# A change to a kernel

A Trainium2 kernel in raw Bass. Each change is traced through the code before it is run; then its result is given, and at the end why.

## The inputs

From the reference program:

~~~python
kernel_name = 'mk_sandwich_d1_jaxref_r2_a9e720'
_drawn_inputs = setup_inputs
def setup_inputs(seed: int=0):
    np.random.seed(seed)
    _w = jnp.asarray
    def _L0_attn_setup():
        import jax, jax.numpy as jnp
        import numpy as np
        H = 16
        W = 128
        NEG = -1000000000.0
        key = jax.random.key(seed)
        k1, k2 = jax.random.split(key)
        x = jax.random.normal(k1, (4, 2048, 512), dtype=jnp.float32)
        w_qkv = jax.random.normal(k2, (512, 1536), dtype=jnp.float32) * 0.02
        return {'x': x, 'w_qkv': w_qkv}
    _L0_attn_in = _L0_attn_setup()
    def _L0_ffn_setup():
        import jax, jax.numpy as jnp
        import numpy as np
        B, S, H, F, E = (8, 1024, 512, 2048, 8)
        INIT_LAMBDA = 0.2
        key = jax.random.key(seed)
        ks = jax.random.split(key, 12)
        std = 0.02
        return {'hidden_states': jax.random.normal(ks[0], (B, S, H), jnp.float32), 'gate_w1': jax.random.normal(ks[1], (H, H), jnp.float32) * 0.01, 'gate_b1': jnp.zeros((H,), jnp.float32), 'gate_w2': jax.random.normal(ks[2], (E, H), jnp.float32) * 0.01, 'gate_b2': jnp.full((E,), INIT_LAMBDA, jnp.float32), 'W1': jax.random.normal(ks[3], (F, H), jnp.float32) * std, 'b1': jax.random.normal(ks[4], (F,), jnp.float32) * std, 'W2': jax.random.normal(ks[5], (H, F), jnp.float32) * std, 'b2': jax.random.normal(ks[6], (H,), jnp.float32) * std, 'TW1': jax.random.normal(ks[7], (E, F, H), jnp.float32) * std, 'Tb1': jax.random.normal(ks[8], (E, F), jnp.float32) * std, 'TW2': jax.random.normal(ks[9], (E, H, F), jnp.float32) * std, 'Tb2': jax.random.normal(ks[10], (E, H), jnp.float32) * std}
    _L0_ffn_in = _L0_ffn_setup()
    _d = {'L0_attn_x': _L0_attn_in['x'], 'L0_attn_w_qkv': _L0_attn_in['w_qkv'], 'L0_ffn_gate_w1': _L0_ffn_in['gate_w1'], 'L0_ffn_gate_b1': _L0_ffn_in['gate_b1'], 'L0_ffn_gate_w2': _L0_ffn_in['gate_w2'], 'L0_ffn_gate_b2': _L0_ffn_in['gate_b2'], 'L0_ffn_W1': _L0_ffn_in['W1'], 'L0_ffn_b1': _L0_ffn_in['b1'], 'L0_ffn_W2': _L0_ffn_in['W2'], 'L0_ffn_b2': _L0_ffn_in['b2'], 'L0_ffn_TW1': _L0_ffn_in['TW1'], 'L0_ffn_Tb1': _L0_ffn_in['Tb1'], 'L0_ffn_TW2': _L0_ffn_in['TW2'], 'L0_ffn_Tb2': _L0_ffn_in['Tb2']}
    _x0 = _d['L0_attn_x']
    _d['L0_attn_x'] = jax.random.normal(jax.random.fold_in(jax.random.key(seed), 1), (4, 2048, 512), dtype=_x0.dtype)
    del _x0
    return _d
def setup_inputs(seed=0):
    import zlib
    import numpy as np
    out = dict(_drawn_inputs(seed))
    spreads = {'L0_ffn_gate_b1': (0.0, 0.737), 'L0_ffn_gate_b2': (0.20000000298023224, 0.2)}
    factors = {'L0_ffn_gate_w1': 3.548, 'L0_ffn_Tb1': 4.153, 'L0_ffn_Tb2': 2.72}
    for name, (base, spread) in spreads.items():
        noise = np.random.default_rng([zlib.crc32(name.encode()), seed]).standard_normal(out[name].shape)
        drawn = base * np.exp(spread * noise) if base else spread * noise
        out[name] = jnp.asarray(drawn.astype(out[name].dtype))
    for name, factor in factors.items():
        out[name] = (out[name] * factor).astype(out[name].dtype)
    return out
~~~

## The kernel

This version passes the check below. Parts that the changes do not touch are left out, as marked.

~~~python
from contextlib import ExitStack
import concourse.bass as bass
from concourse import mybir
ALU = mybir.AluOpType
ACT = mybir.ActivationFunctionType
AX_X = mybir.AxisListType.X
F32 = mybir.dt.float32
F32R = mybir.dt.float32r
P = 128
D = 512
HEADS = 16
E = D // HEADS
WIN = 128
BATCH, SEQ = 4, 2048
TOKENS = BATCH * SEQ
CH = 512
TILES = CH // P
CHUNKS = TOKENS // CH
# ... lines 19 to 22 left out
FF = 2048
EXPERTS = 8
# ... lines 25 to 34 left out
def attention_programs(nc, ident, eps, power, unused, x, w_qkv, qk_dram, v_dram, o_dram):
    KD = D // P
    PAIRS = CHUNKS // 2
# ... lines 38 to 46 left out
    AHEAD, LAG = 3, 2
# ... lines 48 to 50 left out
    FRONT = AHEAD * UNITS // GROUPS
    PIECES = (0, P, D, 2 * D, 3 * D)
    with ExitStack() as ctx:
# ... lines 54 to 165 left out
        def sync(sp, along):
# ... lines 167 to 223 left out
            for T in range(STEPS + LAG):
                if T == 2:
                    for s in range(SLOTS):
                        sp.wait_ge(qk_stored[s], 16 * (1 + CHUNKS * QKG // SLOTS))
# ... lines 228 to 241 left out
                if there(T + AHEAD - 1):
                    row(T + AHEAD - 1)
                if T == 0:
                    sp.wait_ge(v_done, TILES * (CHUNKS + 1))
# ... lines 246 to 252 left out
        def gpsimd(pool, along):
# ... lines 254 to 275 left out
            def parts(m):
# ... lines 277 to 280 left out
            def first_two(g, i):
                m = 2 * g + i
                lo, hi = span(m % W)
                p = parts(m)
# ... lines 285 to 287 left out
                add = pool.tensor_tensor(total[:, g % 2, i], p[0], p[1], ALU.add)
                add.then_inc(part_summed if len(p) > 2 else summed, 1)
            def third(g, i):
                m = 2 * g + i
                lo, hi = span(m % W)
                p = parts(m)
                if len(p) > 2:
                    pool.wait_ge(exp_done, QH * (m - m % W + hi))
                    pool.wait_ge(part_summed, threes(m))
                    pool.tensor_tensor(total[:, g % 2, i], total[:, g % 2, i], p[2], ALU.add).then_inc(summed, 1)
# ... lines 298 to 385 left out
        def vector(dve, along):
# ... lines 387 to 469 left out
            for g in range(GROUPS):
                for y in range(FRONT * g, FRONT * (g + 1)):
                    reduce(y // UNITS, y % UNITS)
                if g < QKG:
                    qk_group(CHUNKS - 1, g)
# ... lines 475 to 478 left out
            for T in range(STEPS + LAG):
                if there(T + AHEAD):
                    for s in range(3):
                        reduce(T + AHEAD, s)
                if there(T + AHEAD - 1):
                    copy_rows(T + AHEAD - 1)
                if there(T + AHEAD):
                    for s in range(3, UNITS):
                        reduce(T + AHEAD, s)
# ... lines 488 to 490 left out
        def tensor(pe, along):
            pe.sem_inc(turned, KD)
            pe.wait_ge(front_const, 4)
            def turn_block(c, p, k):
                pe.wait_ge(xn_done, c + 1)
                pe.wait_ge(xt_lo_done, KD * c + k + 1)
                for t in range(TILES):
                    mm = pe.transpose(turn[k % 2][:, t * P:(t + 1) * P], xn[:, t, k * P:(k + 1) * P], ident[:, :])
                mm.then_inc(turned, 1)
            def product(out, terms):
                for n, (lhs, rhs) in enumerate(terms):
                    mm = pe.matmul(out, lhs, rhs, start=(n == 0), stop=(n == len(terms) - 1))
                return mm
# ... lines 504 to 548 left out
            def keys(g, x):
# ... lines 550 to 559 left out
                else:
                    pe.wait_ge(v_done, TILES * CHUNKS + x + 1)
                pe.matmul(ps_keys[x % TRIO][:, 0:(hi - lo) * WIN], k_st[0:STACK + 1, h, w * WIN:(w + 1) * WIN],
                          q_st[0:STACK + 1, h, lo * WIN:hi * WIN], start=True, stop=True).then_inc(keys_done, 1)
            def turn_max(g):
                pe.wait_ge(reduced, UNITS * (g + 1))
                turned = g - AHEAD - LAG + 1
# ... lines 567 to 570 left out
            def values(g):
# ... lines 572 to 579 left out
                else:
                    pe.wait_ge(v_done, TILES * (CHUNKS + 1))
# ... lines 582 to 591 left out
            def sums(g):
                for i in range(2):
                    pe.wait_ge(summed, 2 * g + i + 1)
                    for h in range(QH):
                        mm = pe.matmul(ps_out[h * E:(h + 1) * E, 2, :], ones[:, i, :], total[:, g % 2, i, h, :],
                                       start=(i == 0), stop=(i == 1), skip_group_check=True)
                mm.then_inc(pv_done, 1)
            def turn_out(g):
                pe.wait_ge(out_copied, g + 1)
                pe.wait_ge(rows_done, min(g + LAG + AHEAD, STEPS))
# ... lines 602 to 607 left out
            def scores(T, units):
                if there(T + AHEAD):
                    for s in units:
                        score(T + AHEAD, s)
# ... lines 612 to 616 left out
            for k in range(KD):
                for t in range(TILES):
                    mm = pe.transpose(opening[k][:, t * P:(t + 1) * P], xn[:, t, k * P:(k + 1) * P], ident[:, :])
                mm.then_inc(turned, 1)
            pe.wait_ge(w_lo_done, 1)
            for k in range(KD):
# ... lines 623 to 625 left out
                mm = pe.matmul(acc[0][:, :], w_lo[:, k, 0:P], xt_hi[:, 0, k, :], start=False, stop=(k == KD - 1))
            mm.then_inc(acc_done, 1)
            for g in range(1, GROUPS):
                if g in (1, QUADS, 2 * QUADS):
                    pe.wait_ge(w_lo_done, (0, 1, QUADS, 2 * QUADS).index(g) + 1)
# ... lines 631 to 639 left out
            for g in range(GROUPS):
                group(CHUNKS - 1, 1, g)
# ... lines 642 to 647 left out
            for T in range(STEPS + LAG):
# ... lines 649 to 657 left out
                if there(T + AHEAD - 1):
                    turn_max(T + AHEAD - 1)
# ... lines 660 to 673 left out
def mix_plan(units):
    first, last, blocks, closing = [], [], [], []
    for b, j0, nj in units:
        for q in range(SEQ // CH):
            first.append(len(blocks))
            blocks += [FF // P * b + j0 + jj for jj in range(nj)]
            last.append(len(blocks) - 1)
            closing.append(j0 + nj == FF // P)
    freed = {n: s for s, n in enumerate(blocks)}
    total = BATCH * FF // P
    upto, done, spare = [], {}, 4.0
    m = EXPERTS * units[0][2]
    for s in range(len(blocks)):
        cost = 0.8 + (3.4 if s - 1 in last and closing[last.index(s - 1)] else 0.0)
        spare = min(spare + 5.44 - cost, 6.0)
        ops = 0
        while spare > 1.5 and ops < (4 if s < 2 else 3) and m < EXPERTS * total:
            n = m // EXPERTS
            if m % EXPERTS == EXPERTS - 1 and n >= W_RING and freed[n - W_RING] > s:
                break
            m += 1
            ops += 1
            spare -= (1.55 if blocks[s] >= FF // P else 1.75) + (0 if m % EXPERTS else 1.25)
            if m % EXPERTS == 0:
                done[n] = s
        upto.append(m)
    return first, last, blocks, freed, upto, done
def half_loader(mix_rows, ring, ring_loaded, start):
    def load(eng, h):
        k, part = divmod(h, EXPERTS + 1)
        half, n = divmod(k, start)
        slot = h % (2 * RING)
        eng.dma_start(ring[:, slot, :], mix_rows[n, part][:, half * D:(half + 1) * D]).then_inc(ring_loaded[slot], 16)
    return load
def expert_loader(mix_rows, ring, ring_loaded):
    def load(eng, i):
        n, part = divmod(i, EXPERTS + 1)
        slot = 2 * (i % RING)
        eng.dma_start(ring[:, slot:slot + 2, :].rearrange("p w d -> p (w d)"),
                      mix_rows[n % (FF // P), part]).then_inc(ring_loaded[slot], 16)
    return load
def gate_ffn_programs(nc, ident, eps, power, unused, front, ends, x, gate_w1, gate_b1, gate_w2, gate_b2, o_dram, b1, b2, tb1, tb2, mix_rows,
                      x1_dram, yh_dram, yl_dram, mb2_dram, out):
    KD = D // P
    BLOCKS = FF // P
# ... lines 719 to 724 stand in the diff
    steps = [(r, s - first[r]) for r in range(len(runs)) for s in range(first[r], last[r] + 1)]
    STEPS, RUNS = len(steps), len(runs)
    START = units[0][2]
    LAST = RUNS - 1
    LATE = PER * (BATCH - 1)
    HALF_TILES = TILES // 2
    EARLY = 3
    PAIRS = QUADS * TOKENS // (2 * WIN)
    UNITS = 2 * QH
    att, x_in, c_x1, c_y, w_in = (front[n] for n in ("att", "x_in", "c_x1", "c_y", "w_in"))
    c_stats, c_moments, c_std, c_rstd, c_shift = (front[n] for n in ("c_stats", "c_moments", "c_std", "c_rstd", "c_shift"))
    c_b1 = front["c_b1"]
    def batch_of(r):
        return units[runs[r][0]][0]
    def chunk_of(r):
        return PER * batch_of(r) + runs[r][1]
    def opens(r):
        return units[runs[r][0]][1] == 0
    def closes(r):
        b, j0, nj = units[runs[r][0]]
        return j0 + nj == BLOCKS
# ... lines 746 to 751 left out
    def mix_order(n, e, half):
        return EXPERTS * (START * half + n) + e if n < START else 2 * EXPERTS * n + 2 * e + half
    def half_order(n, half):
        return START * half + n if n < START else 2 * n + half
    def there(c):
        return 0 <= c < CHUNKS
    def y_slot(q):
        return (q + PER // 2) % PER
    with ExitStack() as ctx:
# ... lines 761 to 766 left out
        w2g = sb("w2g", [P, KD, EXPERTS], F32)
        gate_bias = sb("gate_bias", [EXPERTS, 1], F32)
        gate_sum = sb("gate_sum", [P, KD, CHUNKS], F32)
        mb1 = sb("mb1", [P, BATCH, BLOCKS], F32)
        b1_sb = sb("b1", [P, BLOCKS], F32)
        b_sum = sb("b_sum", [P, KD, BATCH], F32)
        g = sb("g", [EXPERTS, BATCH], F32)
        g_cols = sb("g_cols", [P, BATCH, EXPERTS], F32)
# ... lines 775 to 779 left out
        ring = sb("ring", [P, 2 * RING, D], F32)
# ... lines 781 to 789 left out
        wb_hi = sb("wb_hi", [P, W_RING - START, 2, D], F32R)
        wb_lo = sb("wb_lo", [P, W_RING - START, 2, D], F32R)
        part = sb("part", [P, 2, 2, D], F32)
        wa_hi = sb("wa_hi", [P, START, 2, D], F32R)
        wa_lo = sb("wa_lo", [P, START, 2, D], F32R)
# ... lines 795 to 801 left out
        hid = [psum(f"hid{i}", [P, CH]) for i in range(4)]
        acc = [psum(f"acc{i}", [P, D]) for i in range(TILES)]
        tb1_sb = x1[0:EXPERTS, 1].rearrange("p t d -> p (t d)")
        tb2_sb = x1[0:EXPERTS, 0, 0, :]
        b2_sb = x1[0:BATCH, 0, 1, :]
        g_wide = x1[0:EXPERTS, 0, 2, :].rearrange("p (b n) -> p b n", b=BATCH)
        mb2_rows = x1[0:BATCH, 0, 3, :]
        def w_hi(n):
            slot = n % W_RING
            return wa_hi[:, slot] if slot < START else wb_hi[:, slot - START]
        def w_lo(n):
            slot = n % W_RING
            return wa_lo[:, slot] if slot < START else wb_lo[:, slot - START]
# ... lines 815 to 844 left out
        cols_done = sem("cols_done")
        bias_psum = sem("bias_psum")
        bias_done = sem("bias_done")
        mb2_stored = sem("mb2_stored")
# ... lines 849 to 853 left out
        hid_done = sem("hid_done")
        gelu_done = sem("gelu_done")
# ... lines 856 to 862 left out
        stats_done = sem("stats_done")
        var_done = sem("var_done")
        rstd_done = sem("rstd_done")
        product_done = sem("product_done")
        shift_done = sem("shift_done")
        norm_done = sem("norm_done")
        late_norm_done = sem("late_norm_done")
        end_std_done = sem("end_std_done")
        end_rstd_done = sem("end_rstd_done")
        end_shift_done = sem("end_shift_done")
        end_shifted = sem("end_shifted")
        end_added = sem("end_added")
        added = sem("added")
        end_stored = sem("end_stored")
        out_stored = [sem(f"out_stored{i}") for i in range(PER)]
        load_half = half_loader(mix_rows, ring, ring_loaded, START)
        load_expert = expert_loader(mix_rows, ring, ring_loaded)
        def some(i):
# ... lines 881 to 886 stand in the diff
        def on_scalar(at):
            return at < LATE or at == len(closing) - 2
        def scalar_order(at):
            return min(at, LATE)
        def load_x1(eng, at):
            i = at % 2
            eng.dma_start(x1[:, i], x1_dram[tokens(closing[at]), :].rearrange("(t p) d -> p t d", p=P)).then_inc(x1_loaded[i], 16)
        def end_rows(t0, t1):
            at = chunk_of(LAST) * CH
            return out[at + t0 * P:at + t1 * P, :].rearrange("(t p) d -> p t d", p=P)
        def load_y(eng, b, q):
            rows = slice((PER * b + q) * CH, (PER * b + q + 1) * CH)
            for src, dst in ((yh_dram, y_hi), (yl_dram, y_lo)):
                eng.dma_start(dst[:, y_slot(q)].bitcast(F32),
                              src[:, rows].rearrange("(k p) t -> p k t", p=P)).then_inc(y_loaded[q], 16)
        def landed(c):
            return 16 * sum(2 if i < EARLY else 1 for i in range(c % 2, c + 1, 2))
        def load_rows(sp, dst, src, c, t0, t1, landing):
# ... lines 905 to 921 left out
                    if 0 <= T - first_at < 2:
                        h = 2 * (T - first_at)
                        load_rows(sp, att, o_dram, c, h, h + 2, loaded)
                for c, first_at in enumerate((PAIRS - 22, PAIRS - 20, PAIRS - 7)):
                    if 0 <= T - first_at < 2:
                        h = 2 * (T - first_at)
                        load_rows(sp, x_in, x, c, h, h + 2, x_loaded)
                if PAIRS - 18 <= T < PAIRS - 16:
                    h = 2 * (T - (PAIRS - 18))
                    sp.dma_start(w_in[:, h:h + 2, :], gate_w1[h * P:(h + 2) * P, :].rearrange("(k p) n -> p k n", p=P))\
                      .then_inc(cw_loaded, 16)
                if T == PAIRS - 16:
                    sp.dma_start(c_b1[:, :], gate_b1).then_inc(cw_loaded, 16)
            return step
        def sync(sp):
            def store_yt(c):
                sp.wait_ge(lo_done, KD * (c + 1))
                for dst, half in ((yh_dram, yt_hi), (yl_dram, yt_lo)):
# ... lines 940 to 953 stand in the diff
                    for part in ((0, 1) if e == 0 else (e + 1,)):
                        h = k * LOADS + part
                        if h + 2 * RING < 2 * START * LOADS:
                            load_half(sp, h + 2 * RING)
                        elif h % 2:
                            load_expert(sp, h // 2 + RING)
            def refill(m0, m1):
                for m in range(m0, m1):
                    n, e = divmod(m, EXPERTS)
                    for i in ([n * LOADS + RING] if e == 0 else []) + [n * LOADS + e + 1 + RING]:
                        if i < BATCH * BLOCKS * LOADS:
                            sp.wait_ge(mix_done, mix_order(n, e, 1) + 1)
                            load_expert(sp, i)
            def next_x1(at):
                sp.wait_ge(added, TILES * (at + 1))
                load_x1(sp, at + 2)
            for k in range(-2, CHUNKS):
                if there(k + 5):
                    load(sp, k + 5)
                if there(k + 1):
                    store_yt(k + 1)
                if k == CHUNKS - 6:
                    sp.dma_start(w2g[:, :, :], gate_w2.rearrange("(k p) e -> p k e", p=P)).then_inc(small_loaded, 16)
                    sp.dma_start(gate_bias[:, :], gate_b2).then_inc(small_loaded, 16)
                    for dst, src in ((tb2_sb, tb2), (b1_sb[:, :], b1), (b2_sb, b2[0:BATCH, :]), (tb1_sb, tb1)):
                        sp.dma_start(dst, src).then_inc(bias_loaded, 16)
                    for h in range(2 * RING):
                        load_half(sp, h)
                if k == CHUNKS - 3:
                    for p in range(2):
                        sp.wait_ge(x1_stored[p], 16 * CHUNKS // 2)
                    sp.wait_ge(cw_lo_done, KD)
                    sp.wait_ge(x1_done, TILES * CHUNKS)
                    sp.wait_ge(turned, KD * CHUNKS)
                    for q in range(2):
                        sp.wait_ge(yt_stored[q], 32)
# ... lines 990 to 997 stand in the diff
            sp.wait_ge(yt_stored[1], 64)
            load_y(sp, 0, 3)
            refill_half(3)
            for s in range(STEPS):
                if s == 1:
                    store_mb2(1)
                if s == 4:
                    load_x1(sp, 0)
                    load_x1(sp, 1)
                refill(upto[s - 1] if s else EXPERTS * START, upto[s])
                for run in range(RUNS):
                    if s == last[run] + 2 and opens(run) and runs[run][1] == PER - 1 and batch_of(run) + 1 < BATCH:
                        load_bias(batch_of(run) + 1)
                    if s == last[run] + 4 and closes(run) and closed_before(run) + 2 < len(closing):
                        next_x1(closed_before(run))
            for run in range(RUNS):
                if last[run] + 4 >= STEPS and closes(run) and closed_before(run) + 2 < len(closing):
                    next_x1(closed_before(run))
            for t in range(0, TILES, 2):
                sp.wait_ge(end_added, t + 1)
                sp.dma_start(end_rows(t, t + 1), sums[:, runs[LAST][1], t:t + 1, :]).then_inc(end_stored, 16)
            ahead = closing[-2]
            at = chunk_of(ahead) * CH
            sp.wait_ge(added, TILES * (len(closing) - 1))
            sp.dma_start(out[at + 2 * P:at + CH, :].rearrange("(t p) d -> p t d", p=P), sums[:, runs[ahead][1], 2:TILES])\
              .then_inc(end_stored, 16)
            for q in range(PER):
                sp.wait_ge(out_stored[q], 16 * (BATCH - (q == runs[LAST][1])))
            sp.wait_ge(end_stored, 16 * (TILES + 1))
        def gate_root(pool, c, which):
# ... lines 1028 to 1030 left out
            elif c:
                pool.wait_ge(y_done, c)
            pool.tensor_scalar(c_std[:, which, :], c_moments[:, which, :, 1], EPS, None, ALU.add).then_inc(c_std_done[which], 1)
            pool.wait_ge(c_std_done[which], c + 1)
            pool.tensor_tensor(c_rstd[:, which, :], c_std[:, which, :], power[:, :], ALU.pow).then_inc(c_rstd_done[which], 1)
        def gate_add(pool, c, t):
# ... lines 1037 to 1040 left out
            pool.tensor_tensor(c_x1[:, p, t, :], c_x1[:, p, t, :], x_in[:, p, t, :], ALU.add).then_inc(x1_done, 1)
# ... lines 1042 to 1060 left out
        def gpsimd(pool):
            gate_root(pool, 1, 1)
            for c in range(2, CHUNKS):
                for t in range(TILES):
                    gate_add(pool, c, t)
            def root(at):
                i = at % 2
                pool.wait_ge(stats_done, at + 1)
                pool.tensor_scalar(var[:, i, :], moments[:, i, :, 1], EPS, None, ALU.add).then_inc(var_done, 1)
# ... lines 1070 to 1076 left out
            def add_rows(at, t):
# ... lines 1078 to 1084 left out
                pool.tensor_tensor(rows, rows, x1[:, at % 2, t, :], ALU.add).then_inc(added, 1)
# ... lines 1086 to 1104 left out
        def turn_block(pe, c, k):
# ... lines 1106 to 1109 left out
            elif k == 0:
                pe.wait_ge(ends["reduced"], UNITS * PAIRS)
            elif k == KD - 1:
                pe.wait_ge(ends["norm_done"], PAIRS)
            for t in range(TILES):
                mm = pe.transpose(turn[k][:, t * P:(t + 1) * P], c_y[:, c % 2, t, k * P:(k + 1) * P], ident[:, :])
            mm.then_inc(turned, 1)
        def gate_products(pe, c, m, k):
# ... lines 1118 to 1120 left out
            mm = pe.matmul(c_acc[m][:, :], cw_lo[:, k, cols], yt_hi[:, p, k, :], start=False, stop=(k == KD - 1))
            if k == KD - 1:
                mm.then_inc(gate_done, 1)
        def tensor_along(pe):
            def step(T):
                if T == PAIRS:
                    for k in range(KD - 1):
                        turn_block(pe, 0, k)
                if T == PAIRS + 1:
                    pe.wait_ge(cw_lo_done, KD)
                    pe.wait_ge(ends["exp_done"], UNITS * PAIRS)
                    pe.wait_ge(lo_done, 1)
                    for m in range(KD - 1):
                        gate_products(pe, 0, m, 0)
            return step
        def tensor(pe):
            def gate(c, m):
                pe.wait_ge(relu_done, KD * (c - 1) + m + 1)
                for k in range(KD):
# ... lines 1140 to 1145 stand in the diff
                    pe.wait_ge(small_loaded, 32)
                    pe.wait_ge(lo_done, KD * CHUNKS)
                else:
                    pe.wait_ge(bias_done, biases_by(0))
                pe.wait_ge(sum_done, i + 1)
                for k in range(KD):
                    mm = pe.matmul(hid[3][0:EXPERTS, lo:hi], w2g[:, k, :], b_sum[:, k, lo:hi], start=(k == 0), stop=(k == KD - 1))
                mm.then_inc(g_psum, 1)
            def gate_cols(i):
                lo, hi = some(i)
                for b in range(lo, hi):
                    pe.wait_ge(g_wide_done, b + 1)
# ... lines 1158 to 1172 stand in the diff
                if runs[r][1] == 0:
# ... lines 1174 to 1180 stand in the diff
                if jj == 0 and opens(r):
                    pe.wait_ge(y_loaded[q], 32 * (batch_of(r) + 1))
                for k in range(KD):
                    cols = slice(k * P, (k + 1) * P)
# ... lines 1185 to 1191 stand in the diff
                pe.wait_ge(u_lo_done, s + 1)
                if runs[r][1] == 0:
                    pe.wait_ge(w_lo_done, half_order(n, 1) + 1)
                for t in range(TILES):
                    cols = slice(t * P, (t + 1) * P)
                    if jj == 0:
                        pe.wait_ge(preloaded, TILES * r + t + 1)
                    end = s == last[r]
                    pe.matmul(acc[t][:, :], u_hi[:, s % 3, cols], w_hi(n)[:, 1, :], start=False, stop=False, skip_group_check=True)
                    pe.matmul(acc[t][:, :], u_hi[:, s % 3, cols], w_lo(n)[:, 1, :], start=False, stop=False, skip_group_check=True)
                    pe.matmul(acc[t][:, :], u_lo[:, s % 3, cols], w_hi(n)[:, 1, :], start=False, stop=end,
                              skip_group_check=True).then_inc(used, 1)
            pe.wait_ge(ends["out_copied"], PAIRS)
            gate_products(pe, 0, KD - 1, 0)
            turn_block(pe, 0, KD - 1)
            for k in range(1, KD):
                pe.wait_ge(lo_done, k + 1)
                if k == KD - 1:
                    for j in range(KD):
                        turn_block(pe, 1, j)
                for m in range(KD):
                    gate_products(pe, 0, m, k)
            for k in range(1, CHUNKS - 2):
                gate(k, 0)
                for j in range(KD):
                    turn_block(pe, k + 1, j)
                for m in range(1, KD):
                    gate(k, m)
            gate(CHUNKS - 2, 0)
            for j in range(KD):
                turn_block(pe, CHUNKS - 1, j)
            gate(CHUNKS - 2, 1)
            gate_values(0)
# ... lines 1225 to 1238 stand in the diff
            project(1)
            for s in range(2, STEPS):
                if s + AHEAD < STEPS:
                    hidden(s + AHEAD)
                project(s)
        def take_sqrt(act, c, which):
            act.wait_ge(c_stats_done[which], c + 1)
            act.activation(c_std[:, which, :], c_moments[:, which, :, 1], ACT.Sqrt,
                           bias=eps[:, :]).then_inc(c_std_done[which], 1)
        def attention_tile(act, c, t):
            p = c % 2
            if t == 0:
                act.wait_ge(c_shift_done, c + 1)
                if c >= 2:
                    act.wait_ge(y_done, c - 1)
                    act.wait_ge(x1_stored[p], 16 * (c // 2))
            act.activation(c_x1[:, p, t, :], att[:, p, t, :], ACT.Identity, bias=c_shift[:, t:t + 1],
                           scale=c_rstd[:, 0, t:t + 1]).then_inc(att_done, 1)
# ... lines 1257 to 1280 left out
        def scalar(act):
# ... lines 1282 to 1288 left out
            def gate_values(i):
                lo, hi = some(i)
                act.wait_ge(g_psum, i + 1)
                act.activation(g[:, lo:hi], hid[3][0:EXPERTS, lo:hi], ACT.Identity, bias=gate_bias[:, :], scale=1.0 / SEQ)\
                   .then_inc(g_done, 1)
                act.wait_ge(g_done, i + 1)
                for b in range(lo, hi):
                    act.activation(g_wide[:, b, :], g[:, b:b + 1].to_broadcast([EXPERTS, P]), ACT.Copy).then_inc(g_wide_done, 1)
            def high_half(n, half):
                act.wait_ge(mix_done, mix_order(n, EXPERTS - 1, half) + 1)
                act.activation(w_hi(n)[:, half, :], part[:, n % 2, half, :], ACT.Copy).then_inc(w_hi_done, 1)
            def high_weights(n):
                act.wait_ge(mix_done, mix_order(n, EXPERTS - 1, 1) + 1)
                if n >= W_RING:
                    act.wait_ge(used, TILES * (freed[n - W_RING] + 1))
                act.activation(both_halves(w_hi(n)), both_halves(part[:, n % 2]), ACT.Copy).then_inc(w_hi_done, 2)
            def hidden_block(s):
                act.wait_ge(hid_done, s + 1)
                if s >= 2:
                    act.wait_ge(u_lo_done, s - 1)
                b, j = divmod(blocks[s], BLOCKS)
                act.activation(u[:, s % 2, :], hid[s % 4][:, :], ACT.Gelu_apprx_tanh, bias=mb1[:, b, j:j + 1]).then_inc(gelu_done, 1)
                act.wait_ge(gelu_done, s + 1)
# ... lines 1312 to 1317 left out
            def copy_out(r, t):
                act.wait_ge(used, TILES * last[r] + t + 1)
                if r == 0 and t == 0:
                    act.wait_ge(bias_done, biases_by(1))
                    for p in range(2):
                        act.wait_ge(yt_stored[p], 32 * CHUNKS // 2)
# ... lines 1324 to 1356 left out
                relu(0, m)
            for k in range(1, CHUNKS):
                if k == CHUNKS - 1:
                    high_half(0, 0)
                if there(k + 3):
                    take_sqrt(act, k + 3, 0)
                if there(k):
                    relu(k, 0)
                for j in range(KD):
                    if there(k + 1):
                        high(act, k + 1, j)
                if there(k + 3):
                    attention_tiles(k + 3)
                if there(k):
                    relu(k, 1)
                if there(k + 2):
                    take_sqrt(act, k + 2, 1)
                if k == CHUNKS - 2:
# ... lines 1375 to 1383 stand in the diff
            for t in range(TILES):
                preload(0, t)
            hidden_block(1)
            high_half(0, 1)
            hidden_block(2)
            high_half(1, 1)
            hidden_block(3)
# ... lines 1391 to 1397 stand in the diff
                    hidden_block(s + AHEAD)
                for r in range(RUNS):
                    if s == last[r] and r != LAST:
                        next_run(r)
                for n in ready[len(soon):]:
                    high_weights(n)
                for r in range(RUNS):
                    if s == last[r] + 3 and closes(r) and closed_before(r) < LATE:
                        normalise(r)
            end = closed_before(LAST)
            act.activation(unused[:, :], eps[:, :], ACT.Sqrt)
            normalise(closing[-2])
            act.wait_ge(stats_done, len(closing))
            act.activation(var[:, end % 2, :], moments[:, end % 2, :, 1], ACT.Sqrt, bias=eps[:, :]).then_inc(end_std_done, 1)
            act.wait_ge(end_shift_done, 1)
            act.wait_ge(x1_loaded[end % 2], 16 * (end // 2 + 1))
            for t in range(TILES):
                rows = x1[:, end % 2, t, :]
# ... lines 1416 to 1419 left out
        def stats_tile(dve, c, which, t):
# ... lines 1421 to 1423 left out
            elif t == 0:
# ... lines 1425 to 1427 left out
        def gather_stats(dve, c, which):
            for t in range(TILES):
                dve.wait_ge(chain[which], TILES * c + t + 1)
                mm = dve.bn_aggr(c_moments[:, which, t, :], c_stats[:, which, t, :])
            mm.then_inc(c_stats_done[which], 1)
# ... lines 1433 to 1445 left out
        def make_y(dve, c):
            if c >= 2:
                dve.wait_ge(turned, KD * (c - 1))
            for t in range(TILES):
                mm = dve.tensor_scalar(c_y[:, c % 2, t, :], c_x1[:, c % 2, t, :], c_moments[:, 1, t, 0:1],
                                       c_rstd[:, 1, t:t + 1], ALU.subtract, ALU.mult)
            mm.then_inc(y_done, 1)
# ... lines 1453 to 1479 left out
                    make_shift(dve, 2)
                    for k in range(KD):
                        dve.wait_ge(cw_hi_done, k + 1)
                        dve.tensor_tensor(cw_lo[:, k, :], w_in[:, k, :], cw_hi[:, k, :], ALU.subtract).then_inc(cw_lo_done, 1)
                    low(dve, 0, 0)
                if T == PAIRS:
                    for k in range(1, KD - 1):
                        low(dve, 0, k)
            return step
        def vector(dve):
            def batch_sums(i):
                lo, hi = some(i)
                dve.wait_ge(relu_done, KD * PER * hi)
                dve.tensor_reduce(b_sum[:, :, lo:hi], gate_sum[:, :, PER * lo:PER * hi].rearrange("p k (b c) -> p k b c", b=hi - lo),
                                  AX_X, ALU.add).then_inc(sum_done, 1)
            def gate_cols(i):
                lo, hi = some(i)
                dve.wait_ge(cols_psum, i + 1)
# ... lines 1498 to 1513 stand in the diff
                    base = half_order(n, half) * LOADS
                    base_slot, slot, turns = base % (2 * RING), (base + 1 + e) % (2 * RING), base // (2 * RING) + 1
                    base_sem, slot_sem = base_slot, slot
                else:
                    base_sem, slot_sem, turns = 0, 2 * (1 + e), n + 1
                    base_slot, slot = base_sem + half, slot_sem + half
                if e == 0:
                    dve.wait_ge(ring_loaded[base_sem], 16 * turns)
                dve.wait_ge(ring_loaded[slot_sem], 16 * turns)
                if e == 0:
                    if n >= 2:
                        dve.wait_ge(w_hi_done, half_order(n - 2, 1) + 1)
                    so_far = ring[:, base_slot, :]
                else:
                    dve.wait_ge(mix_done, mix_order(n, e - 1, half) + 1)
                    so_far = part[:, n % 2, half, :]
                dve.scalar_tensor_tensor(out=part[:, n % 2, half, :], in0=ring[:, slot, :],
                                         scalar=g_cols[:, b, e:e + 1], in1=so_far,
                                         op0=ALU.mult, op1=ALU.add).then_inc(mix_done, 1)
            def mix_half(n, half, e0, e1):
                for e in range(e0, e1):
                    mix(n, e, half)
            def mix_both(m):
                n, e = divmod(m, EXPERTS)
                for half in range(2):
                    mix(n, e, half)
            def low_half(n, half):
                dve.wait_ge(w_hi_done, half_order(n, half) + 1)
                dve.tensor_tensor(w_lo(n)[:, half, :], part[:, n % 2, half, :], w_hi(n)[:, half, :], ALU.subtract).then_inc(w_lo_done, 1)
            def low_weights(n):
                dve.wait_ge(w_hi_done, 2 * (n + 1))
                dve.tensor_tensor(both_halves(w_lo(n)), both_halves(part[:, n % 2]), both_halves(w_hi(n)),
# ... lines 1546 to 1549 left out
            def row_stats(r):
# ... lines 1551 to 1557 left out
                for t in range(TILES):
                    dve.wait_ge(stats_chain, TILES * at + t + 1)
                    mm = dve.bn_aggr(moments[:, i, t, :], stats[:, i, t, :])
                mm.then_inc(stats_done, 1)
# ... lines 1562 to 1569 left out
            def end_stats():
# ... lines 1571 to 1574 left out
                for t in range(TILES):
                    dve.wait_ge(stats_chain, TILES * (len(closing) - 1) + t + 1)
                    mm = dve.bn_aggr(moments[:, i, t, :], stats[:, i, t, :])
                mm.then_inc(stats_done, 1)
            def end_tiles():
# ... lines 1580 to 1586 left out
                for t in range(TILES):
                    dve.wait_ge(end_shifted, t + 1)
                    dve.scalar_tensor_tensor(out=sums[:, runs[LAST][1], t, :], in0=acc[t][:, :], scalar=rstd[:, i, t:t + 1],
                                             in1=x1[:, i, t, :], op0=ALU.mult, op1=ALU.add).then_inc(end_added, 1)
# ... lines 1591 to 1597 left out
                low(dve, 1, j)
            take_stats(dve, 3, 0)
            invert(dve, 3, 0)
            make_shift(dve, 3)
            for k in range(1, CHUNKS - 1):
                if there(k + 3):
                    take_stats(dve, k + 3, 0)
                    invert(dve, k + 3, 0)
                    make_shift(dve, k + 3)
                for j in range(KD):
                    if there(k + 1):
                        low(dve, k + 1, j)
                if there(k + 2):
                    take_stats(dve, k + 2, 1)
                    invert(dve, k + 2, 1)
                    make_y(dve, k + 2)
                if k == CHUNKS - 3:
                    batch_sums(0)
# ... lines 1616 to 1646 stand in the diff
                    if s == last[r] + 1 and closes(r):
                        row_stats(r)
                    if s == last[r] + 2 and closes(r) and not on_scalar(closed_before(r)):
# ... lines 1650 to 1656 stand in the diff
                    low_weights(n)
                for m in ops[1:]:
                    mix_both(m)
            end_stats()
            end_tiles()
        return (sync, gpsimd, scalar, vector, tensor), (sync_along, gpsimd_along, scalar_along, vector_along, tensor_along)
def attention_and_mixed_ffn(nc, x, w_qkv, gate_w1, gate_b1, gate_w2, gate_b2, b1, b2, tb1, tb2, mix_rows, out):
    def scratch(name, shape):
        return nc.dram_tensor(name, shape, F32, kind="Internal").ap()
    qk_dram = scratch("qk_scratch", [2, 2, P, QUADS, TOKENS])
    v_dram = scratch("v_scratch", [QUADS, TOKENS, QH * E])
    o_dram = scratch("o_scratch", [TOKENS, D])
    x1_dram = scratch("x1_scratch", [TOKENS, D])
    yh_dram = scratch("yh_scratch", [D, TOKENS])
    yl_dram = scratch("yl_scratch", [D, TOKENS])
    mb2_dram = scratch("mb2_scratch", [BATCH, D])
    ident = nc.alloc_sbuf_tensor("ident", [P, P], F32).ap()
    const = nc.alloc_sbuf_tensor("const", [P, TILES + 2], F32).ap()
# ... lines 1675 to 1699 left out
def kernel(**inputs):
# ... lines 1701 to 1704 left out
    def blocks(w1, w2):
# ... lines 1706 to 1709 left out
    mixed = np.concatenate((blocks(a["W1"], a["W2"])[None], blocks(a["TW1"], a["TW2"])), 0)
# ... lines 1711 to 1732 left out
~~~

## The check

Each version is built for the chip and then run in the instruction-level simulator with its race detector on. The run must end, and the outputs must be finite and agree with the reference within bounds. A version can fail by a data race, a semaphore race, a deadlock, NaN or inf, wrong values, a read of memory that it has not written, or a refusal by the build. The simulator fills memory that was never written with NaN and refuses most reads of bytes that still belong to an earlier tile.

## Change 1, to the kernel above

~~~diff
--- before.py
+++ after.py
@@ -719,6 +719,7 @@
     PER = SEQ // CH
     LOADS = EXPERTS + 1
     AHEAD = 2
+    HEAD = 2
     units = ffn_units()
     first, last, blocks, freed, upto, done = mix_plan(units)
     runs = [(u, q) for u in range(len(units)) for q in range(PER)]
@@ -881,6 +882,10 @@
             return (0, 1) if i == 0 else (1, BATCH)
         def biases_by(i):
             return 2 if i == 0 else 2 + BATCH
+        def bias_rows_by(i):
+            return 1 if i == 0 else biases_by(0) + 1
+        def bias_bank(i):
+            return hid[2] if i == 0 else hid[0]
         def tokens(r):
             return slice(chunk_of(r) * CH, (chunk_of(r) + 1) * CH)
         closing = [r for r in range(RUNS) if closes(r)]
@@ -940,14 +945,14 @@
                     sp.dma_start(dst[:, c * CH:(c + 1) * CH].rearrange("(k p) t -> p k t", p=P),
                                  half[:, c % 2].bitcast(F32)).then_inc(yt_stored[c % 2], 16)
             def load_bias(b):
+                sp.wait_ge(mb2_stored, 16 * (2 if b else 1))
                 if b:
                     sp.wait_ge(preloaded, TILES * opened_by(b - 1))
                 sp.dma_start(bias[:, :], mb2_dram[b:b + 1, :].to_broadcast([P, D])).then_inc(mb2_loaded, 16)
             def store_mb2(i):
                 lo, hi = some(i)
-                sp.wait_ge(bias_done, biases_by(i))
+                sp.wait_ge(bias_done, bias_rows_by(i))
                 sp.dma_start(mb2_dram[lo:hi, :], mb2_rows[0:hi - lo, :]).then_inc(mb2_stored, 16)
-                sp.wait_ge(mb2_stored, 16 * (i + 1))
             def refill_half(k):
                 for e in range(EXPERTS):
                     sp.wait_ge(mix_done, EXPERTS * k + e + 1)
@@ -990,8 +995,8 @@
                         load_y(sp, 0, q)
             refill_half(0)
             store_mb2(0)
+            refill_half(1)
             load_bias(0)
-            refill_half(1)
             sp.wait_ge(yt_stored[0], 64)
             load_y(sp, 0, 2)
             refill_half(2)
@@ -1140,6 +1145,8 @@
                     if m == 0:
                         pe.wait_ge(lo_done, KD * c + k + 1)
                     gate_products(pe, c, m, k)
+                    if c == CHUNKS - 1 and m == 0:
+                        bias_cols(0, k, KD)
             def gate_values(i):
                 lo, hi = some(i)
                 if i == 0:
@@ -1158,15 +1165,21 @@
                     mm = pe.matmul(hid[3][:, 8 + b * EXPERTS:8 + (b + 1) * EXPERTS], g_wide[:, b, :], ident[0:EXPERTS, 0:EXPERTS],
                                    start=True, stop=True, skip_group_check=True)
                 mm.then_inc(cols_psum, 1)
-            def biases(i):
+            def bias_rows(i):
                 lo, hi = some(i)
                 pe.wait_ge(bias_loaded, 16 * 4)
-                pe.wait_ge(cols_done, i + 1)
-                for j in range(BLOCKS):
+                if i:
+                    pe.wait_ge(gelu_done, 1)
+                pe.matmul(bias_bank(i)[0:hi - lo, :], g[:, lo:hi], tb2_sb, start=True, stop=True).then_inc(bias_psum, 1)
+            def bias_cols(i, part, parts):
+                lo, hi = some(i)
+                if part == 0:
+                    pe.wait_ge(cols_done, i + 1)
+                for j in range(BLOCKS * part // parts, BLOCKS * (part + 1) // parts):
                     mm = pe.matmul(hid[3][:, 64 + (hi - lo) * j:64 + (hi - lo) * (j + 1)], tb1_sb[:, j * P:(j + 1) * P], g[:, lo:hi],
                                    start=True, stop=True, skip_group_check=True)
-                mm.then_inc(bias_psum, 1)
-                pe.matmul(hid[2][0:hi - lo, :], g[:, lo:hi], tb2_sb, start=True, stop=True).then_inc(bias_psum, 1)
+                if part == parts - 1:
+                    mm.then_inc(bias_psum, 1)
             def hidden(s):
                 r, jj = steps[s]
                 n = blocks[s]
@@ -1174,7 +1187,7 @@
                     pe.wait_ge(w_lo_done, half_order(n, 0) + 1)
                 if s >= 4:
                     pe.wait_ge(gelu_done, s - 3)
-                elif s >= 2:
+                elif s == 3:
                     pe.wait_ge(bias_done, biases_by(1))
                 q = runs[r][1]
                 slot = y_slot(q)
@@ -1185,7 +1198,10 @@
                     pe.matmul(hid[s % 4][:, :], w_hi(n)[:, 0, cols], y_hi[:, slot, k, :], start=(k == 0), stop=False)
                     pe.matmul(hid[s % 4][:, :], w_hi(n)[:, 0, cols], y_lo[:, slot, k, :], start=False, stop=False)
                     mm = pe.matmul(hid[s % 4][:, :], w_lo(n)[:, 0, cols], y_hi[:, slot, k, :], start=False, stop=(k == KD - 1))
-                mm.then_inc(hid_done, 1)
+                    if k == KD - 1:
+                        mm.then_inc(hid_done, 1)
+                    if s == 2 and k >= KD // 2:
+                        bias_cols(1, k - KD // 2, KD - KD // 2)
             def project(s):
                 r, jj = steps[s]
                 n = blocks[s]
@@ -1225,14 +1241,14 @@
             gate(CHUNKS - 2, 2)
             gate_cols(0)
             gate(CHUNKS - 2, 3)
-            biases(0)
+            bias_rows(0)
             for m in range(KD):
                 gate(CHUNKS - 1, m)
             hidden(0)
             gate_values(1)
+            hidden(1)
             gate_cols(1)
-            hidden(1)
-            biases(1)
+            bias_rows(1)
             hidden(2)
             project(0)
             hidden(3)
@@ -1375,9 +1391,10 @@
                     act.activation(unused[:, :], eps[:, :], ACT.Gelu_apprx_tanh)
                     gate_values(0)
                 for m in range(2, KD):
+                    if k == CHUNKS - 1 and m == KD - 1:
+                        high_half(1, 0)
                     if there(k):
                         relu(k, m)
-            high_half(1, 0)
             hidden_block(0)
             gate_values(1)
             act.wait_ge(relu_done, KD * CHUNKS)
@@ -1391,7 +1408,7 @@
             next_run(0)
             for s in range(2, STEPS):
                 ready = ready_by(s)
-                soon = [n for n in ready if blocks.index(n) <= s + AHEAD]
+                soon = [n for n in ready if blocks.index(n) <= s + AHEAD + 1]
                 for n in soon:
                     high_weights(n)
                 if s + AHEAD < STEPS:
@@ -1498,16 +1515,18 @@
                 dve.tensor_copy(g_cols[:, lo:hi, :].rearrange("p b e -> p (b e)"),
                                 hid[3][:, 8 + lo * EXPERTS:8 + hi * EXPERTS]).then_inc(cols_done, 1)
                 dve.wait_ge(cols_done, i + 1)
-            def biases(i):
+            def bias_rows(i):
                 lo, hi = some(i)
                 dve.wait_ge(bias_psum, 2 * i + 1)
+                if i:
+                    dve.wait_ge(mb2_stored, 16)
+                dve.tensor_tensor(mb2_rows[0:hi - lo, :], bias_bank(i)[0:hi - lo, :], b2_sb[0:hi - lo, :], ALU.add).then_inc(bias_done, 1)
+            def bias_cols(i):
+                lo, hi = some(i)
+                dve.wait_ge(bias_psum, 2 * i + 2)
                 for b in range(lo, hi):
                     dve.tensor_tensor(mb1[:, b, :], hid[3][:, 64:64 + (hi - lo) * BLOCKS].rearrange("p (j b) -> p b j", b=hi - lo)[:, b - lo, :],
                                       b1_sb[:, :], ALU.add).then_inc(bias_done, 1)
-                dve.wait_ge(bias_psum, 2 * i + 2)
-                if i:
-                    dve.wait_ge(mb2_stored, 16)
-                dve.tensor_tensor(mb2_rows[0:hi - lo, :], hid[2][0:hi - lo, :], b2_sb[0:hi - lo, :], ALU.add).then_inc(bias_done, 1)
             def mix(n, e, half):
                 b = n // BLOCKS
                 if n < START:
@@ -1616,31 +1635,33 @@
             gate_cols(0)
             mix_half(0, 0, 0, 8)
             mix_half(1, 0, 0, 2)
-            biases(0)
+            bias_rows(0)
             mix_half(1, 0, 2, 4)
             low_half(0, 0)
+            bias_cols(0)
             mix_half(1, 0, 4, 8)
-            batch_sums(1)
             mix_half(0, 1, 0, 2)
             low_half(1, 0)
             mix_half(0, 1, 2, 4)
-            gate_cols(1)
+            batch_sums(1)
             mix_half(0, 1, 4, 6)
             low_hidden(0)
             mix_half(0, 1, 6, 8)
-            mix_half(1, 1, 0, 2)
             low_half(0, 1)
-            biases(1)
-            mix_half(1, 1, 2, 4)
+            gate_cols(1)
+            bias_rows(1)
+            mix_half(1, 1, 0, 4)
             low_hidden(1)
-            mix_half(1, 1, 4, 6)
+            bias_cols(1)
+            mix_half(1, 1, 4, 8)
             low_hidden(2)
-            mix_half(1, 1, 6, 8)
             low_half(1, 1)
+            for m in range(EXPERTS * START, EXPERTS * START + HEAD):
+                mix_both(m)
             low_hidden(3)
             for s in range(STEPS):
                 ready = ready_by(s)
-                soon = [n for n in ready if blocks.index(n) <= s + AHEAD]
+                soon = [n for n in ready if blocks.index(n) <= s + AHEAD + 1]
                 for n in soon:
                     low_weights(n)
                 for r in range(RUNS):
@@ -1650,7 +1671,7 @@
                         late_normalise(r)
                 if 2 <= s and s + AHEAD < STEPS:
                     low_hidden(s + AHEAD)
-                ops = list(range(upto[s - 1] if s else EXPERTS * START, upto[s]))
+                ops = list(range(upto[s - 1] if s else EXPERTS * START + HEAD, upto[s]))
                 for m in ops[:1]:
                     mix_both(m)
                 for n in ready[len(soon):]:
~~~

### Trace

1. Hunks in order.
   - `HEAD = 2`; new helpers `bias_rows_by` and `bias_bank` (`hid[2]` or `hid[0]`).
   - `load_bias` gains a wait on `mb2_stored`. `store_mb2` waits for `bias_rows_by(i)` and loses its trailing wait on `mb2_stored`. `refill_half(1)` moves before `load_bias(0)`.
   - PE: `biases` splits into rows and cols. `bias_cols(0)` is spread through `gate(CHUNKS-1, 0)` and `bias_cols(1)` through `hidden(2)`. Only `s == 3` now waits for `biases_by(1)`. `hidden(1)` moves before `gate_cols(1)`.
   - ScalarE: `high_half(1, 0)` moves before the last `relu`. `soon` gains one step on both ScalarE and VectorE.
   - VectorE: biases split, the opening reordered, and two `mix_both` calls run ahead.

2. Counts of `bias_psum`: PE gives rows(0) 1, cols(0) 2, rows(1) 3, cols(1) 4. VectorE waits 2i+1 and 2i+2, which match. Counts of `bias_done`: rows(0) gives 1, cols(0) gives 2 (one batch), rows(1) gives 3, cols(1) gives 6 (three batches). `bias_rows_by` is 1 and 3; `biases_by` is 2 and 6. All agree.

3. Do the bias matmuls collide in a bank? rows(0) writes `hid[2]` after `lo_done` reached KD*CHUNKS in `gate_values(0)`. cols(0) writes `hid[3]` columns 64..79 after `cols_done` 1. `gate_values(1)` waits `bias_done` 2, so VectorE has left `hid[2]` and `hid[3]` before `hidden(2)` writes `hid[2]`. rows(1) writes `hid[0]` after `gelu_done` 1, so ScalarE has left it. `hidden(3)` waits `bias_done` 6, which also protects `hid[0]` before `hidden(4)`. cols(1) inside `hidden(2)` waits `cols_done` 2. `start=True` on `hid[3]` does not disturb the group open in `hid[2]`, a different bank. These accesses are ordered.

4. Is `mb1[:, 0]` written before `hidden_block(0)`? VectorE `bias_cols(0)` now follows `low_half(0, 0)`, so `hid_done` 1 no longer covers it. ScalarE `high_half(1, 0)` waits `mix_done` 16, whose last increments follow `bias_cols(0)` on VectorE's FIFO queue, and it precedes `hidden_block(0)`. That wait carries the order.

5. Does the opening deadlock? VectorE `bias_cols(0)` needs PE `gate(15, 0)`, which needs `relu(14, 0)`. ScalarE `high_half(1, 0)` needs `mix_done` 16, which does not depend on `relu(15, 3)`, because `batch_sums(1)` has moved later. `gate_values(1)` on PE needs `sum_done` 2, after `relu(15, 3)`. ScalarE `high_half(0, 1)` follows `hidden_block(1)`, whose PE part now precedes `gate_cols(1)`, so VectorE `low_half(0, 1)` before `gate_cols(1)` can finish. cols(1) in `hidden(2)` waits only on VectorE `gate_cols(1)`. No cycle is seen.

6. Does `HEAD` agree with `upto`? Taking START = 2, at s=0 spare is min(4+5.44-0.8, 6)=6. Three ops at 1.75 leave 0.75, so `upto[0]` is 19, above 16+2. Ops 16 and 17 run early, and s=0 starts from 18. `part[:, 0]` is protected from ScalarE's reads by `w_hi_done` 3, and from VectorE's own `low_half(0, 1)` by the wait for `cols_done` 2 in `gate_cols(1)`. The earlier `soon` is applied on ScalarE and VectorE alike, keeping the cumulative counts in order of n.

7. Which orders went away with the removed wait in `store_mb2`? First store: `load_bias(0)` now waits `mb2_stored` 16 and VectorE waits 16 before rewriting `mb2_rows`. Both close. `load_bias(1)` waits 32. The mb2 values pass through DRAM safely, and no wait for 16 can be met by the second store, which is issued only after `bias_done` 3.

8. What else touches the source of the second store? `mb2_rows = x1[0:BATCH, 0, 3, :]`. The store at s == 1 reads `mb2_rows[0:3]`, that is x1 partitions 0..2, buffer 0, t=3. At s == 4 the sync queue issues `load_x1(sp, 0)`, which writes all of `x1[:, 0]`, t=0..3 on 128 partitions. These are the same bytes. Formerly `sp.wait_ge(mb2_stored, 32)` at the end of `store_mb2(1)` stood between them.

9. Does another wait close it? Between s=1 and s=4 sync runs `refill`, which waits on `mix_done`, a VectorE counter that does not depend on the second store. The first wait for 32 is in `load_bias(1)`, at `last[3] + 2`. With START blocks per run, `last[3]` is 4*START-1, so even START = 1 gives s=5, and START = 2 gives s=9. VectorE waits only for 16. `load_x1` itself has no wait. No path from the store's completion to the load exists.

10. Does the shared queue order them? The Trainium skill on DMA says nothing orders DMAs across the 16 engines, and the order a kernel author has is the completion semaphore. The store has three rows, so k is 3, one row per engine; the 128-partition load puts partitions 0..3 on engine 0. Rows of partitions 1 and 2 are read by engines 1 and 2 and overwritten by engine 0. Issue order on sync therefore does not protect the read.

11. `tb1_sb = x1[0:8, 1]` was checked similarly, since `store_mb2(1)` now waits only for 3. The `refill` waits on `mix_done` for m ≥ 16 come after VectorE passed `bias_psum` 4, so PE has read `tb1_sb` before `load_x1(sp, 1)`. That side closes; `tb2_sb`, `b2_sb` and `g_wide` close through `bias_done` 3.

12. Weighing: the counts, banks and progress hold. The store of `mb2_rows` against `load_x1(sp, 0)` is unordered on every schedule, though several microseconds usually separate them, so values would probably survive. A race detector should report the SBUF write against the outstanding DMA read. The forecast is a data race; the remaining doubt is whether the detector treats one issuing queue as ordered.

Verdict before the run: it fails with a data race (chance of passing: 17 in 100).

### Result

The version failed with a data race.

~~~text
RaceCondition: Single-core race (core 0)
WRITE(e_x1) without proper synchronization with prior op READ(e_x1) that updates e_mb2_stored to 32, but this WRITE only waited on e_mb2_stored >= 16. Both are SDMA packets (numbered per (queue, engine) ring, over the whole run, in the order their producers registered them): prior is packets on HWDGE queue of SP (qSPDynamicHW) engines 0,1,2 (#1159 on engine 0); current is packets on HWDGE queue of SP (qSPDynamicHW) engines 0,1,2,3,4,5,6,7,8,9,10,11,12,13,14,15 (#1168 on engine 0): the two DMAs spray these bytes over their engines differently (or the simulator does not know which engine moves w [cut]
Prior Instruction I-1818 :  SP DMACopy wait:S[e_bias_done]>=3 out=[dt.float32@mb2_scratch_set+512:[[512, 3], [1, 512]]] in=[dt.float32@e_x1_set+1536:[[4096, 3], [1, 512]]] queue=qSPDynamicHW mode=Copy oob_is_err=True cce_op=AluOpType.bypass single_packet=False ant_dge_precooked=True  update:S[e_mb2_stored]+=16
Current Instruction I-1835 :  SP DMACopy out=[dt.float32@e_x1_set:[[4096, 128], [512, 4], [1, 512]]] in=[dt.float32@x1_scratch_set:[[512, 128], [65536, 4], [1, 512]]] queue=qSPDynamicHW mode=Copy oob_is_err=True cce_op=AluOpType.bypass single_packet=False ant_dge_precooked=True  update:S[e_x1_loaded0]+=16
~~~

## Trying a fix

Steps 8 to 10 found this fault. Instruction I-1818 is `store_mb2(1)`, reading three rows of `e_x1` and raising `e_mb2_stored` to 32; I-1835 is `load_x1(sp, 0)`, covered only by the wait for 16. The message is cut after its account of the rings.

~~~diff
--- before.py
+++ after.py
@@ -1008,4 +1008,5 @@
                     store_mb2(1)
                 if s == 4:
+                    sp.wait_ge(mb2_stored, 32)
                     load_x1(sp, 0)
                     load_x1(sp, 1)
~~~

The wait for 32 needs both stores complete, so `load_x1(sp, 0)` can overwrite `mb2_rows` only after the second store has read them. Both stores were issued earlier on the sync queue, and neither needs `load_x1`, so no cycle arises. `load_x1(sp, 1)` stays covered by the `mix_done` waits. The remaining risk is a fault hidden behind this one, in the reordered opening or in lines left out; the printed counts and banks agree, which keeps it modest. Chance of passing: 87 in 100.

The patched version passed the check.

The run confirms that the wait for 32 closes the reported race and that no other fault shows; the patched version was not run on a chip. It cures the fault and keeps every part of the change. From `s == 4` on, sync holds both x1 loads and the later refills until the second store has landed. The end of `store_mb2(1)` would be another place for the wait.

## Why change 1 failed

The rule comes from the Trainium skill's page on DMA: DMAs are ordered by a wait on the earlier DMA's full completion increment, and being issued from one queue is no substitute. Before the change, `sp.wait_ge(mb2_stored, 16 * (i + 1))` at the end of `store_mb2` held sync until the second store had landed. By the page a chip is exposed too, since nothing orders different engines. Whether bytes would actually be lost is not run.

The trace in hindsight. The forecast was right. Steps 8 to 10 decided it: the alias of `mb2_rows`, the missing wait for 32, and the spread over different engines. One reason in step 5 is false: `mix_done` 16 does not depend on `relu(15, 3)`, but not because `batch_sums(1)` moved later. Before the change it already stood after `mix_half(1, 0, 4, 8)`, which gives the sixteenth increment. The conclusion of step 5 stands. The `bias_done` values 1, 2, 3 and 6, `last[3] + 2` equal to 9 for START = 2 (5 for START = 1), and three store engines all hold; the message confirms the last.

Step 6 rested on an assumed START = 2, since `ffn_units` is left out. The "several microseconds" in step 12 was a guess and is not run.

The result settles the doubt in step 12: the detector does not treat one issuing queue as ordered when the two DMAs spray bytes over different engines. The trace named no second fault, and the run of the patched version showed none.

To carry over. When a completion wait at the end of a DMA store is moved to a later consumer, list every view that aliases the store's source and check that each later write to those bytes, by a DMA or by an engine, is still ordered after the store's reads. A wait for the store's full count before the write, direct or through other waits, gives that order.
